# A change to a kernel

A Trainium2 kernel in raw Bass for eight cores. Each change is traced through the code before it is run; then its result is given, and at the end why.

## The inputs

The reference program's inputs, by name, type and shape, before any split over the cores:

~~~text
L0_attn_x: float32 [4, 4096, 1024]
L0_attn_ln1_w: float32 [1024]
L0_attn_ln1_b: float32 [1024]
L0_attn_qkv_w: float32 [3072, 1024]
L0_attn_qkv_b: float32 [3072]
L0_attn_proj_w: float32 [1024, 1024]
L0_attn_proj_b: float32 [1024]
L0_attn_ln2_w: float32 [1024]
L0_attn_ln2_b: float32 [1024]
L0_attn_fc1_w: float32 [4096, 1024]
L0_attn_fc1_b: float32 [4096]
L0_attn_fc2_w: float32 [1024, 4096]
L0_attn_fc2_b: float32 [1024]
L0_ffn_w1: float32 [8, 1024, 512]
L0_ffn_b1: float32 [8, 512]
L0_ffn_w2: float32 [8, 512, 1024]
L0_ffn_b2: float32 [8, 1024]
L0_ffn_centroids: float32 [8, 1024]
L0_ffn_w_route: float32 [8, 1024]
L0_c: float32 [4, 1024]
L0_wmod: float32 [1024, 6144]
~~~

## The kernel

This version passes the check below. Parts that the changes do not touch are left out, as marked.

~~~python
import numpy as np
import ml_dtypes
import concourse.bass as bass
import concourse.mybir as mybir
from concourse.bass_utils import run_bass_kernel_spmd
F32 = mybir.dt.float32
BF16 = mybir.dt.bfloat16
U32 = mybir.dt.uint32
AF = mybir.ActivationFunctionType
ALU = mybir.AluOpType
AX = mybir.AxisListType
ts = bass.ts
D = 1024
TOK = 128
NT_OWN = 16
# ... lines 16 to 19 left out
NEXP = 8
DEXP = 512
EPS = 1e-5
NT_A = 12
# ... lines 24 to 29 stand in the diff
class Sem:
    def __init__(self, h):
# ... lines 32 to 34 left out
    def bump(self, k=1):
        self.n += k
        return (self, k)
class Emitter:
# ... lines 39 to 42 left out
    def wait(self, eng, sem, val):
        if val > 0:
            self.on(eng, lambda e, s=sem.h, v=val: e.wait_ge(s, v))
    def op(self, eng, fn, inc=None):
        if inc is None:
            self.on(eng, fn)
        else:
            sem, k = inc
            self.on(eng, lambda e, f=fn, s=sem.h, kk=k: f(e).then_inc(s, kk))
class Arena:
    def __init__(self, nc, base, top):
        b0 = (base + 31) & ~31
        nbytes = ((top - b0) // 32) * 32
        big = nc.alloc_sbuf_tensor_at("arena", [128, nbytes], mybir.dt.uint8,
                                      offset=b0)
        self.views = {d: big.bitcast(d).ap() for d in (F32, BF16, U32)}
# ... lines 59 to 61 left out
    def alloc(self, name, shape, dtype):
        esz = 2 if dtype == BF16 else 4
        elems = int(np.prod(shape[1:]))
        off = (self.off + 31) & ~31
        assert off + elems * esz <= self.top, (
            f"SBUF arena overflow: {name} {elems * esz}B at {off}")
# ... lines 68 to 73 stand in the diff
        return nc.dram_tensor(name, list(shape), dtype, kind="ExternalInput").ap()
    x_ext = din("x_ext", [NT_EXT * TOK, D])
    wqkvT = din("wqkvT", [D, 3 * D])
    wprojT = din("wprojT", [D, D])
    wfc1T = din("wfc1T", [D, DFF])
    wfc2T = din("wfc2T", [DFF, D])
    w1_in = din("w1_in", [NEXP, D, DEXP])
    w2_in = din("w2_in", [NEXP, DEXP, D])
    wmod = din("wmod", [D, 6 * D])
    wrouteT = din("wrouteT", [D, NEXP])
    cent_in = din("cent_in", [NEXP, D])
    b2_in = din("b2_in", [NEXP, D])
    qkvb_fm = din("qkvb_fm", [128, 24])
    projb_row = din("projb_row", [1, D])
    fc1b_fm_in = din("fc1b_fm_in", [128, 32])
    fc2b_row = din("fc2b_row", [1, D])
    b1_row = din("b1_row", [1, NEXP * DEXP])
    ln1_fm = din("ln1_fm", [128, 16])
    ln2_fm = din("ln2_fm", [128, 16])
# ... lines 93 to 98 stand in the diff
    ident32_in = din("ident32_in", [128, 128])
    def scr(name, shape, dtype=F32):
        return nc.dram_tensor(name, list(shape), dtype, kind="Internal").ap()
    s_h = scr("s_h", [NT_OWN, TOK, D])
    s_x1 = scr("s_x1", [NT_OWN, TOK, D])
# ... lines 104 to 113 stand in the diff
    ones32 = sb("ones32", [1, 128], F32)
    ident_bf = sb("ident_bf", [128, 128], BF16)
    ident32 = sb("ident32", [128, 128], F32)
    b2_bf = sb("b2_bf", [NEXP, D], BF16)
# ... lines 118 to 121 left out
    def rs(i):
        return repl[:, i * D:(i + 1) * D]
    A = Arena(nc, nc.sbuf_base, nc.sbuf_top)
# ... lines 125 to 128 left out
    def bf(i):
        if i < 4:
            return pairs_ps[i // 2].ap()[:, (i % 2) * 512:(i % 2) * 512 + 512]
        return banks[i - 4].ap()
    def bb(i):
        if i < 4:
            return pairs_ps[i // 2].bitcast(BF16).ap()[
                :, (i % 2) * 1024:(i % 2) * 1024 + 1024]
        return banks[i - 4].bitcast(BF16).ap()
    E = Emitter()
    sem_stack = []
    def _alloc_sem(name):
        cm = nc.semaphore(name)
        h = cm.__enter__()
        sem_stack.append(cm)
# ... lines 144 to 152 left out
    def barrier():
        for eng in ENGS:
            E.op(eng, lambda e: e.drain(), inc=BAR.bump())
        tgt = BAR.n
        for eng in ENGS:
            E.wait(eng, BAR, tgt)
# ... lines 159 to 161 left out
    def need(eng, *toks):
        for tk in toks:
            if tk is None or had.get((eng, id(tk[0])), 0) >= tk[1]:
                continue
            had[(eng, id(tk[0]))] = tk[1]
            E.wait(eng, tk[0], tk[1])
    def run(eng, fn, *toks):
        need(eng, *toks)
        E.op(eng, fn, inc=ES[eng].bump())
        return (ES[eng], ES[eng].n)
# ... lines 172 to 174 left out
    def move(eng, dst, src, sem, *toks):
        need(eng, *toks)
        E.op(eng, lambda e: e.dma_start(dst, src), inc=sem.bump(16))
        return (sem, sem.n)
# ... lines 179 to 202 left out
    def v3(a, n):
        return a.rearrange("p (c w) -> p c w", c=n)
# ... lines 205 to 207 left out
    A.off = A.base
# ... lines 209 to 214 left out
    A.off = off_k
    wmod_a = A.alloc("wmod_a", [128, 8 * 2048], BF16)
    A.off = off_k2
# ... lines 218 to 224 left out
    A.off = off_h
# ... lines 226 to 228 left out
    A.off = off_p
    Pb = [A.alloc(f"Pb{i}", [128, 2 * WIN], BF16) for i in range(2)]
    pT = [A.alloc(f"pT{i}", [128, 2 * WIN], BF16) for i in range(2)]
    ao = A.alloc("ao", [128, D], BF16)
# ... lines 233 to 239 stand in the diff
    stx = [A.alloc(f"stx{i}", [128, 16], F32) for i in range(2)]
    sth = [A.alloc(f"sth{i}", [128, 16], F32) for i in range(2)]
# ... lines 242 to 245 left out
    cfm = A.alloc("cfm", [128, 8], F32)
    wr_st = A.alloc("wr_st", [128, 64], F32)
# ... lines 248 to 254 stand in the diff
    qT3 = v3(qT, 8)
    vR3 = v3(vR, 8)
    aT3 = [v3(a, 8) for a in aT]
    wm3 = v3(wmod_a, 8)
    cb3 = v3(cbc, 8)
# ... lines 260 to 262 left out
    dsem = {n: _alloc_sem(f"d_{n}") for n in (
# ... lines 264 to 266 left out
    T_c = move("sync", cfm[:, :], c_fm[:, :], dsem["c"])
    T_ln1 = move("sync", lnfm[:, :], ln1_fm[:, :], dsem["ln1"])
    T_qkbin = move("sync", qkb[:, :], qkvb_fm[:, :], dsem["qkb"])
    move("sync", ident_bf[:, :], ident_bf_in[:, :], dsem["id"])
    T_id = move("sync", ident32[:, :], ident32_in[:, :], dsem["id"])
    T_xl, T_a, T_hst, T_hrdy, T_tr = {}, {}, {}, {}, {}
    def load_x(e):
        T_xl[e] = move("sync", xr[e % 3][:, :], x_ext[ts(e, 128), :],
                       dsem[f"x{e % 3}"], T_a.get(e - 3), T_hst.get(e - 3))
# ... lines 276 to 278 left out
    move("sync", v3(wr_st, 8), wr_src, dsem["cen"])
    T_cen = move("sync", cent[:, :], cent_in[:, :], dsem["cen"])
    T_wm = [move("gpsimd", wm3[:, 2 * i:2 * i + 2, :],
                 wmod_s[:, 2 * i:2 * i + 2, 0:2048], dsem[f"wm{i}"])
# ... lines 283 to 285 left out
    for nm in ("K", "V", "Q"):
        T_w[nm] = move("gpsimd", wq3[:, :, COL[nm]:COL[nm] + 1024],
                       wqkv_s[:, :, COL[nm]:COL[nm] + 1024], dsem["w" + nm])
    T_wp = move("gpsimd", wp3, wproj_s, dsem["wP"])
    T_pb = move("gpsimd", projb_bf[0:1, :], projb_row[0:1, :], dsem["pb"])
    T_mk = move("gpsimd", mask_bf[0:1, :], maskrow[0:1, :], dsem["mk"])
    T_b2 = move("gpsimd", b2_bf[:, :], b2_in[:, :], dsem["b2"])
# ... lines 293 to 336 left out
    def ln_parts(e):
# ... lines 338 to 351 left out
        def p4():
            if 1 <= e <= 16:
                T_hst[e] = move("sync", s_h[e - 1, :, :], x[:, :],
                                dsem[f"sh{e % 3}"], T_hrdy[e])
# ... lines 356 to 378 left out
    def qk_unit(g, kind, m):
# ... lines 380 to 388 left out
        tk = mms(bf(FB[i])[:, 0:n],
                 [(wq3[:, k, c:c + 128], aT3[g % 2][:, k, lo * 128:hi * 128])
                  for k in range(8)], fdone[i], T_ws[kind],
                 *[T_aT[t0 + j] for j in range(lo, hi)])
        def evac():
            ring, dst = (8, qT3) if kind == "Q" else (12, kT3)
            p0 = ((t0 + lo) % ring) * 128
            fdone[i] = run("scalar", lambda en: en.activation(
                dst[:, m, p0:p0 + n], bf(FB[i])[:, 0:n], AF.Identity,
                bias=qkb[:, c // 128:c // 128 + 1],
                scale=QSCALE if kind == "Q" else 1.0), tk, T_wb[kind])
# ... lines 400 to 405 left out
        tk = mms(bf(FB[i])[:, :],
                 [(aT3[g % 2][:, k, ts(e % 4, 128)],
                   wq3[:, k, 2048 + n * 512:2048 + n * 512 + 512])
                  for k in range(8)], fdone[i], T_ws["V"], T_aT[e])
# ... lines 410 to 514 left out
    def proj_unit(e, n):
# ... lines 516 to 518 left out
        tk = mms(bf(FB[i])[:, :],
                 [(aoT[e % 2][:, ts(k, 128)], wp3[:, k, ts(n, 512)])
                  for k in range(8)]
                 + [(ones_bf[0:1, 0:128], c1_bf[0:1, ts(n, 512)])],
                 fdone[i], T_aoT[e], T_wp, T_c1)
        if n == 1:
            T_pj[e] = tk
        def evac():
# ... lines 527 to 529 left out
            if n == 1:
                T_x1st[t] = move("sync", s_x1[t, :, :], h2[t % 2][:, :],
                                 dsem[f"s1{t % 2}"], T_x1[t])
        return evac
    def load_h(t):
        T_h2l[t] = move("sync", h2[t % 2][:, :], s_h[t, :, :],
                        dsem[f"h{t % 2}"], T_hst[t + 1], T_x1st.get(t - 2))
# ... lines 537 to 562 left out
    tk = run("scalar", lambda e: e.activation(
        cssq[0:8, :], cent[0:8, :], AF.Square, accum_out=css[0:8, 0:1]), T_cen)
    tk = run("gpsimd", lambda e: e.tensor_scalar(
        css[0:8, 1:2], css[0:8, 0:1], 1e-24, None, ALU.max), tk)
    tk = run("gpsimd", lambda e: e.tensor_tensor(
        css[0:8, 0:1], css[0:8, 1:2], nhalf[0:8, :], ALU.pow), tk, T_nhalf)
    tk = run("vector", lambda e: e.tensor_scalar(
        cnorm_bf[0:8, :], cent[0:8, :], css[0:8, 0:1], None, ALU.mult), tk)
# ... lines 571 to 578 left out
    def load_mod(i):
        T_mld[i] = move("gpsimd", wq4, wmod_s[:, :, 2048 + 256 * i:2304 + 256 * i],
                        dsem["wq"], T_mq.get(i - 1))
    def clamp(g, tmp, tok):
        tk = run("vector", lambda e: e.scalar_tensor_tensor(
            tmp, g, -1.0, g, ALU.mult, ALU.max), tok)
        tk = run("vector", lambda e: e.tensor_scalar(
            tmp, tmp, 0.25, None, ALU.max), tk)
        tk = run("vector", lambda e: e.tensor_scalar(
            g, g, 0.0, 2.0, ALU.is_ge, ALU.mult), tk)
        return run("vector", lambda e: e.scalar_tensor_tensor(
            g, g, -1.0, tmp, ALU.add, ALU.mult), tk)
    def mod_unit(i):
# ... lines 592 to 600 left out
        def evac():
# ... lines 602 to 604 left out
            if j in (0, 3):
                tk = clamp(g, mrow[0:1, 256:512], tk)
# ... lines 607 to 621 stand in the diff
    lnq = []
    wins = {0: (1, 2, 14), 16: (2, 3, 30), 48: (3, 4, 30), 80: (4, None, 30)}
    left = 1
    first_q = 0
    for p in range(0, NP + 6):
# ... lines 627 to 644 left out
        if p % 8 == 2 and p // 8 < NT_OWN:
# ... lines 646 to 648 left out
        if 0 <= t < NT_OWN:
            k = (p - 10) % 8
            if k == 0:
                evs.append(ao_unit(t + 1))
            elif k in (1, 2):
# ... lines 654 to 661 stand in the diff
                if len(evs) == 2:
                    for ev in evs:
                        ev()
                    evs = []
                evs.append(queue.pop(0)())
# ... lines 667 to 669 left out
        for _ in range(nl):
# ... lines 671 to 677 left out
    for n in ("s10", "s11", "sh0", "sh1", "sh2", "mr", "z"):
        need("sync", (dsem[n], dsem[n].n))
    barrier()
    A.off = A.base
    lg_all = A.alloc("lg_all", [128, NT_OWN * 8], F32)
    mk_all = A.alloc("mk_all", [128, NT_OWN * 16], F32)
    vm_all = A.alloc("vm_all", [128, NT_OWN * 8], F32)
    idx_all = A.alloc("idx_all", [128, NT_OWN * 2], U32)
# ... lines 686 to 691 left out
    x1r = [A.alloc(f"x1r{i}", [128, D], F32) for i in range(4)]
    xres = [A.alloc(f"xres{i}", [128, D], F32) for i in range(2)]
# ... lines 694 to 700 stand in the diff
    fc2b_bf = A.alloc("fc2b_bf", [1, D], BF16)
    lnfm2 = A.alloc("lnfm2", [128, 16], F32)
# ... lines 703 to 707 left out
    mskb = A.alloc("mskb", [128, 8], BF16)
    rows = A.alloc("rows", [128, 8], F32)
# ... lines 710 to 715 stand in the diff
    wfc1_s = wfc1T.rearrange("(k p) f -> p k f", p=128)
# ... lines 717 to 723 stand in the diff
    CAP = (CAP_A, CAP_B)
    bound = {}
    def set_bounds(e):
        for h in range(2):
# ... lines 728 to 733 stand in the diff
    T_m1, T_res, T_s2, T_s2st, T_u, T_h2 = {}, {}, {}, {}, {}, {}
    T_h2st, T_sc2, T_h2t, T_h2e, T_sq, T_lg = {}, {}, {}, {}, {}, {}
    T_lgd, T_pos, T_posd, T_msk, T_idx, T_macc = {}, {}, {}, {}, {}, {}
    def load_x1(t):
        T_m1[t] = move("sync", x1r[t % 4][:, :], s_x1[t, :, :],
                       msem[f"x{t % 4}"], T_s2st.get(t - 4), T_u.get(t - 4))
    def load_res(t):
        T_res[t] = move("sync", xres[t % 2][:, :], x_ext[ts(t + 1, 128), :],
                        msem[f"r{t % 2}x"], T_s2.get(t - 2))
    load_x1(0)
    load_x1(1)
    T_ln2 = move("sync", lnfm2[:, :], ln2_fm[:, :], msem["ln"])
    T_fb = move("sync", fc1b_fm[:, :], fc1b_fm_in[:, :], msem["fb"])
    for t in (2, 3):
        load_x1(t)
    T_row = [move("sync", rs(i), wide(j), msem[f"r{i}"])
             for i, j in ((0, 2), (1, 1), (2, 0))]
# ... lines 751 to 756 stand in the diff
        T_f1[q] = move("gpsimd", wf1[:, :, ts(q, 512)], wfc1_s[:, :, ts(q, 512)],
                       msem[f"f1{q}"])
        T_f2[q] = move("gpsimd", wf2[:, ts(q, 4), :], wfc2_s[:, ts(q, 4), :],
                       msem[f"f2{q}"])
        if q == 3:
            T_f2b = move("gpsimd", fc2b_bf[0:1, :], fc2b_row[0:1, :],
                         msem["f2b"])
# ... lines 764 to 785 left out
        tk = {}
# ... lines 787 to 829 left out
    def take_out(g):
        for lt in range(2):
            t = 2 * g + lt
            for n in range(2):
                T_pa[(t, n)] = run("vector", lambda e, lt=lt, n=n, t=t:
                                   e.tensor_tensor(
                                       x1r[t % 4][:, ts(n, 512)],
                                       bf(4 + 2 * lt + n)[:, :],
                                       x1r[t % 4][:, ts(n, 512)], ALU.add),
                                   T_2o[t], T_zb[t])
    def out_parts(t):
        y, st, hb = x1r[t % 4], sty_[t % 2], h2b[t % 2]
        tk = {}
        def p1():
            tk["a"] = run("vector", lambda e: e.tensor_tensor(
                y[:, :], y[:, :], rs(2), ALU.mult), T_pa[(t, 1)], T_row[2])
        def p2():
# ... lines 847 to 854 stand in the diff
            tk["s"] = ln_stats(y, st, T_s2[t])
            tk["r"] = ln_rstd(st, st[:, 14:15], tk["s"])
        def p4():
            T_u[t] = run("vector", lambda e: e.scalar_tensor_tensor(
                rs(3), y[:, :], st[:, 12:13], rs(0), ALU.subtract, ALU.mult),
                tk["s"], T_row[0])
        def p5():
            T_h2[t] = run("vector", lambda e: e.scalar_tensor_tensor(
                hb[:, :], rs(3), st[:, 14:15], rs(1), ALU.mult, ALU.add),
                T_u[t], tk["r"], T_row[1], T_h2st.get(t - 2),
                *T_sc2.get(t - 2, ()), T_h2t.get(t - 2), T_sq.get(t - 2))
            T_h2st[t] = move("sync", s_h2[t, :, :], hb[:, :],
                             msem[f"sh{t % 2}"], T_h2[t])
            if t + 4 < NT_OWN:
                load_x1(t + 4)
        return [p1, p2, p3, p4, p5]
    def route_parts(t):
        hb, rn, h = h2b[t % 2], rin[t % 2], 0 if t < NT_A else 1
# ... lines 873 to 878 stand in the diff
                sqj[:, :], hb[:, :], AF.Square, accum_out=rn[:, 0:1]), T_h2[t],
                T_sq.get(t - 1))
            T_h2t[t] = transposes(bb(0), hb, 8, T_h2[t], bk0[0])
        def p2():
            bk0[0] = T_h2e[t] = run("vector", lambda e: e.tensor_copy(
                h2T[:, :], bb(0)[:, :]), T_h2t[t], T_lg.get(t - 1))
# ... lines 885 to 893 left out
        def p4():
            tk["r"] = run("vector", lambda e: e.tensor_scalar(
                rows[:, :], bf(1)[:, 0:8], rn[:, 2:3], None, ALU.mult),
                T_lg[t], tk["rn"])
            T_lgd[t] = run("vector", lambda e: e.tensor_tensor(
                lg, bf(1)[:, 8:16], rows[:, :], ALU.add), tk["r"])
            tk["v"] = run("vector", lambda e: e.max(vm, lg), T_lgd[t])
            tk["m1"] = run("vector", lambda e: e.tensor_scalar(
                mk[:, 0:8], lg, vm[:, 0:1], None, ALU.is_ge), tk["v"])
            T_msk[t] = run("vector", lambda e: e.tensor_scalar(
                mskb[:, :], lg, vm[:, 1:2], None, ALU.is_ge), tk["v"],
                T_pos.get(t - 1))
# ... lines 906 to 911 stand in the diff
                T_msk[t], T_tri, T_lgd[t])
            T_pos[t] = run("tensor", lambda e: e.matmul(
                bf(1)[:, 16:24], onesq[:, :], macc[h][:, :], start=False,
                stop=True), T_macc[h], T_onesq)
        def p6():
            run("vector", lambda e: e.tensor_scalar(
                past[:, :], bf(1)[:, 16:24], float(CAP[h]), 2 * FAR, ALU.is_ge,
                ALU.mult), T_pos[t])
            tk["w"] = T_posd[t] = run("vector", lambda e: e.tensor_tensor(
                rows[:, :], bf(1)[:, 16:24], base_c[:, ts(h, 8)], ALU.add),
                T_pos[t], T_bc, T_lgd[t])
            tk["w"] = run("vector", lambda e: e.tensor_tensor(
                rows[:, :], rows[:, :], past[:, :], ALU.add), tk["w"])
            T_macc[h] = run("vector", lambda e: e.tensor_tensor(
                macc[h][:, :], macc[h][:, :], mskb[:, :], ALU.add), T_pos[t])
            r = rows[:, :]
            r2 = bass.AP(r.tensor, r.offset, [[r.ap[0][0], 128], [0, 2], [1, 8]])
            tk["p"] = run("vector", lambda e: e.tensor_tensor(
                v3(prod, 2), v3(mk, 2), r2, ALU.mult), tk["w"], tk["m2"])
            tk["q"] = run("vector", lambda e: e.reduce_sum(
                pick[:, :], v3(prod, 2), axis=AX.X), tk["p"])
            tk["s"] = run("vector", lambda e: e.tensor_scalar(
                pick[:, :], pick[:, :], FAR, None, ALU.subtract), tk["q"])
# ... lines 935 to 948 stand in the diff
    for t in range(2):
        for f in prep_parts(t):
# ... lines 951 to 975 left out
    for n in ["sh0", "sh1"] + [f"s{i}" for i in range(4)]:
        need("sync", (msem[n], msem[n].n))
    for n in [f"g{i}" for i in range(4)]:
        need("gpsimd", (msem[n], msem[n].n))
    barrier()
    A.off = off_r
# ... lines 982 to 997 stand in the diff
    bad_bf = A.alloc("bad_bf", [128, 1], BF16)
    flag = A.alloc("flag", [1, 1], U32)
    w13 = v3(w1_bf, 64)
    w23 = v3(w2_bf, 32)
    xT3 = v3(xT, 8)
    hT3 = v3(hT, 4)
    w1_s = w1_in.rearrange("e (k p) f -> e p k f", p=128)
    w2_s = w2_in.rearrange("e (k p) f -> e p k f", p=128)
# ... lines 1006 to 1020 stand in the diff
        for j in range(-(-CAP[h] // 128)):
            TILES.append((i, j, e * CAP[h] + j * 128))
# ... lines 1023 to 1034 stand in the diff
    T_gb = move("sync", rs(0), wide(3), esem["gb"])
    for e_ in range(NEXP):
        c = ident_bf[0:8, e_:e_ + 1]
# ... lines 1038 to 1055 stand in the diff
        bad[:, 0:1], nsel[:, :], AX.X, ALU.max), tk)
    for h in range(2):
        tk = run("tensor", lambda e, h=h: e.matmul(
            bf(3)[:, ts(h, 8)], onesq[:, :], macc[h][:, :], start=True,
            stop=True))
    for h in range(2):
        tk2 = run("vector", lambda e, h=h: e.tensor_scalar(
            cnt[:, ts(h, 8)], bf(3)[:, ts(h, 8)], float(CAP[h]) - 1.0, None,
            ALU.subtract), tk)
    T_cnt = tk2
    tk = run("vector", lambda e: e.tensor_reduce(
        bad[:, 1:2], cnt[:, :], AX.X, ALU.max), tk2)
    tk = run("vector", lambda e: e.tensor_reduce(
        bad[:, 2:3], bad[:, 0:2], AX.X, ALU.max), tk, T_n)
    tk = run("vector", lambda e: e.tensor_scalar(
        bad_bf[:, :], bad[:, 2:3], 1.5, None, ALU.is_ge), tk)
    tk = run("tensor", lambda e: e.matmul(
        bf(3)[0:1, 16:17], bad_bf[:, :], onesq[:, 0:1], start=True, stop=True),
        tk)
    T_flag = run("vector", lambda e: e.tensor_copy(flag[0:1, :],
                                                   bf(3)[0:1, 16:17]), tk)
# ... lines 1077 to 1085 stand in the diff
        h, ex = ITEMS[i]
        w = CAP[h]
        nt = -(-w // 128)
        u = 4 * i + m
        T_f1[(i, m)] = mms(bf(2 + u % 2)[:, 0:w],
                           [(w13[:, ex * 8 + k, ts(m, 128)], xT3[:, k, 0:w])
                            for k in range(8)],
                           T_g.get(u - 2), T_e1[ex], T_flag,
                           *[T_xe[first[i] + j] for j in range(nt)])
        T_g[u] = run("scalar", lambda e: e.activation(
            hT3[:, m, 0:w], bf(2 + u % 2)[:, 0:w], AF.Gelu,
            bias=b1fm[:, 4 * ex + m:4 * ex + m + 1]), T_f1[(i, m)], T_b1,
            T_f2.get(first[i] - 1))
    def second_mm(n):
        i, j, r0 = TILES[n]
# ... lines 1101 to 1158 stand in the diff
        for n in nxt.get(i + 1, ()):
# ... lines 1160 to 1187 stand in the diff
    A.off = off_e
    hrow = [A.alloc(f"hrow{i}", [128, D], BF16) for i in range(2)]
# ... lines 1190 to 1193 left out
    b1r = A.alloc("b1r", [1, NEXP * DEXP], BF16)
    gx = [A.alloc(f"gx{i}", [128, 8 * NT_OWN], F32) for i in range(2)]
    gs = A.alloc("gs", [128, 2 * NT_OWN], F32)
    gTb = A.alloc("gTb", [8, NT_OWN * TOK], BF16)
    yd = A.alloc("yd", [128, D], F32)
    sd = A.alloc("sd", [128, D], F32)
    assert A.off <= off_f
    fsem = {n: _alloc_sem(f"f_{n}") for n in ("b1", "h0", "h1", "s", "o")}
    T_fb1 = move("gpsimd", b1r[0:1, :], b1_row[0:1, :], fsem["b1"])
# ... lines 1203 to 1208 stand in the diff
             tk)
    tk2 = run("vector", lambda e: e.tensor_tensor(m3, l3, over(v1), ALU.is_ge))
    tk = run("vector", lambda e: e.tensor_tensor(
        gx[0][:, :], gx[0][:, :], gx[1][:, :], ALU.mult), tk, tk2)
    tk = run("vector", lambda e: e.reduce_sum(gs[:, 0:16], x3, axis=AX.X), tk)
    tk = run("vector", lambda e: e.reciprocal(gs[:, 16:32], gs[:, 0:16]), tk)
    T_gd = run("vector", lambda e: e.tensor_tensor(
        x3, x3, over(gs[:, 16:32]), ALU.mult), tk)
    prev = None
    for t in range(NT_OWN):
        tk = run("tensor", lambda e, t=t: e.transpose(
            bf(0)[0:8, 0:128], gx[0][:, ts(t, 8)], ident32[:, :]), T_gd, prev)
# ... lines 1221 to 1223 left out
    f_t, f_e, f_o, f_ost, f_tt = {}, {}, {}, {}, {}
    tok_he = tok_g = tok_gt = tok_tt = tok_te = tok_y = None
    for t in range(NT_OWN):
        tk = move("sync", hrow[t % 2][:, :], s_h2[t, :, :], fsem[f"h{t % 2}"],
                  f_tt.get(t - 2))
        T_sd = move("sync", sd[:, :], s_s2[t, :, :], fsem["s"], f_ost.get(t - 1))
# ... lines 1230 to 1232 left out
        for ex in range(NEXP):
# ... lines 1234 to 1247 left out
            for nn in range(2):
                for k in range(4):
                    tk = run("tensor", lambda e, k=k, nn=nn, ex=ex: e.matmul(
                        bf(4 + nn)[:, :], tTd[:, ts(k, 128)],
                        w23[:, ex * 4 + k, ts(nn, 512)],
                        start=(ex == 0 and k == 0), stop=False), tok_te, tok_y)
            f_e[(t, ex)] = tk
        for nn in range(2):
            f_o[t] = run("tensor", lambda e, nn=nn, t=t: e.matmul(
                bf(4 + nn)[:, :], gTb[0:8, ts(t, 128)], b2_bf[0:8, ts(nn, 512)],
                start=False, stop=True))
        for nn in range(2):
            tok_y = run("vector", lambda e, nn=nn: e.tensor_tensor(
                yd[:, ts(nn, 512)], bf(4 + nn)[:, :], rs(0)[:, ts(nn, 512)],
# ... lines 1262 to 1268 stand in the diff
    def last_part(eng):
        need(eng, T_flag)
        def fn(e):
            reg = e.alloc_register(f"flag_{eng}")
            e.reg_load(reg, flag[0:1, 0:1])
            with e.If_ne(reg, 0):
                for f in general[eng]:
                    f(e)
        E.on(eng, fn)
    for eng in ENGS:
        last_part(eng)
# ... lines 1280 to 1285 stand in the diff
        "wqkvT": np.ascontiguousarray(np.asarray(inputs["L0_attn_qkv_w"], f32).T),
        "wprojT": np.ascontiguousarray(np.asarray(inputs["L0_attn_proj_w"], f32).T),
        "wfc1T": np.ascontiguousarray(np.asarray(inputs["L0_attn_fc1_w"], f32).T),
        "wfc2T": np.ascontiguousarray(np.asarray(inputs["L0_attn_fc2_w"], f32).T),
        "w1_in": np.ascontiguousarray(np.asarray(inputs["L0_ffn_w1"], f32)),
        "w2_in": np.ascontiguousarray(np.asarray(inputs["L0_ffn_w2"], f32)),
        "wmod": np.ascontiguousarray(np.asarray(inputs["L0_wmod"], f32)),
        "wrouteT": np.ascontiguousarray(
            np.asarray(inputs["L0_ffn_w_route"], f32).T),
        "cent_in": np.ascontiguousarray(
            np.asarray(inputs["L0_ffn_centroids"], f32)),
        "b2_in": np.ascontiguousarray(np.asarray(inputs["L0_ffn_b2"], f32)),
# ... lines 1298 to 1300 left out
        "fc1b_fm_in": np.ascontiguousarray(
            np.asarray(inputs["L0_attn_fc1_b"], f32).reshape(32, 128).T),
        "fc2b_row": np.asarray(inputs["L0_attn_fc2_b"], f32)[None, :].copy(),
        "b1_row": np.asarray(inputs["L0_ffn_b1"], f32).reshape(1, -1).copy(),
        "ln1_fm": np.ascontiguousarray(np.concatenate([
            np.asarray(inputs["L0_attn_ln1_w"], f32).reshape(8, 128),
            np.asarray(inputs["L0_attn_ln1_b"], f32).reshape(8, 128)]).T),
        "ln2_fm": np.ascontiguousarray(np.concatenate([
            np.asarray(inputs["L0_attn_ln2_w"], f32).reshape(8, 128),
            np.asarray(inputs["L0_attn_ln2_b"], f32).reshape(8, 128)]).T),
        "b1_fm_in": np.ascontiguousarray(
            np.asarray(inputs["L0_ffn_b1"], f32).reshape(32, 128).T),
        "tri_in": np.triu(np.ones((128, 128)), 1).astype(ml_dtypes.bfloat16),
# ... lines 1314 to 1319 stand in the diff
    in_maps = []
    for core in range(8):
        b = core // 2
        half = core % 2
        s0 = half * 2048
        ext = np.zeros((NT_EXT * TOK, D), f32)
# ... lines 1326 to 1346 left out
def kernel(**inputs):
    in_maps = _stage_inputs(inputs)
    nc = _get_program()
    res = run_bass_kernel_spmd(nc, in_maps, core_ids=list(range(8)))
    out = np.zeros((4, 4096, 1024), np.float32)
# ... lines 1352 to 1357 stand in the diff
~~~

## The check

Each version is built for the chip and then run in the instruction-level simulator with its race detector on. The run must end, and the outputs must be finite and agree with the reference within bounds. A version can fail by a data race, a semaphore race, a deadlock, NaN or inf, wrong values, a read of memory that it has not written, or a refusal by the build. The simulator fills memory that was never written with NaN and refuses most reads of bytes that still belong to an earlier tile.

## Change 1, to the kernel above

~~~diff
--- before.py
+++ after.py
@@ -24,6 +24,8 @@
 CAP_A = 512
 CAP_B = 192
 FAR = 1e6
+NT_ALL = NT_OWN + 4
+ROWW = D // 2 + 9
 INV_D = 1.0 / D
 QSCALE = 0.125
 ENGS = ("sync", "tensor", "vector", "scalar", "gpsimd")
@@ -68,6 +70,12 @@
         c0 = off // esz
         self.off = off + elems * esz
         return self.views[dtype][0:shape[0], c0:c0 + elems]
+    def again(self, a, dtype):
+        esz = 2 if a.dtype == BF16 else 4
+        to = 2 if dtype == BF16 else 4
+        c0 = a.offset % a.ap[0][0]
+        n = a.ap[1][1]
+        return self.views[dtype][0:a.ap[0][1], c0 * esz // to:(c0 + n) * esz // to]
 def build_program():
     nc = bass.Bass("TRN2", target_bir_lowering=False, detect_race_conditions=False)
     def din(name, shape, dtype=F32):
@@ -93,6 +101,9 @@
     b1_fm_in = din("b1_fm_in", [128, 32])
     tri_in = din("tri_in", [128, 128], BF16)
     base_in = din("base_in", [128, 16])
+    tid_in = din("tid_in", [128, 16])
+    spare_a = din("spare_a", [NEXP * CAP_A, 9], U32)
+    spare_b = din("spare_b", [NEXP * CAP_B + 64, 9], U32)
     c_fm = din("c_fm", [128, 8])
     maskrow = din("maskrow", [1, 2 * WIN])
     ident_bf_in = din("ident_bf_in", [128, 128], BF16)
@@ -104,10 +115,9 @@
     s_s2 = scr("s_s2", [NT_OWN, TOK, D])
     s_modrow = scr("s_modrow", [1, 4 * D])
     s_h2 = scr("s_h2", [NT_OWN, TOK, D], BF16)
-    s_xs = [scr("s_xsa", [NEXP * CAP_A, D], BF16),
-            scr("s_xsb", [NEXP * CAP_B + 64, D], BF16)]
-    s_ys = [scr("s_ysa", [NEXP * CAP_A, D]), scr("s_ysb", [NEXP * CAP_B, D])]
-    y_out = nc.dram_tensor("y", [NT_OWN, TOK, D], F32, kind="ExternalOutput").ap()
+    s_xs = [scr("s_xsa", [NEXP * CAP_A, ROWW], U32),
+            scr("s_xsb", [NEXP * CAP_B + 64, ROWW], U32)]
+    y_out = nc.dram_tensor("y", [NT_ALL * TOK, D], F32, kind="ExternalOutput").ap()
     def sb(name, shape, dtype):
         return nc.alloc_sbuf_tensor(name, list(shape), dtype).ap()
     ones_bf = sb("ones_bf", [1, 128], BF16)
@@ -233,7 +243,7 @@
     aoT = [A.alloc(f"aoT{i}", [128, D], BF16) for i in range(2)]
     mask_bf = A.alloc("mask_bf", [1, 2 * WIN], BF16)
     c1_bf = A.alloc("c1_bf", [1, D], BF16)
-    projb_bf = A.alloc("projb_bf", [1, D], BF16)
+    projb_bf = aoT[0][0:1, :]
     ssum = [A.alloc(f"ssum{i}", [128, HEADS], F32) for i in range(2)]
     rrec = [A.alloc(f"rrec{i}", [128, HEADS], F32) for i in range(2)]
     nmax = [A.alloc(f"nmax{i}", [128, 2], F32) for i in range(2)]
@@ -248,7 +258,7 @@
     css = A.alloc("css", [8, 2], F32)
     wmod_q = A.alloc("wmod_q", [128, 8 * 256], BF16)
     mrow = A.alloc("mrow", [1, 2 * 256], F32)
-    zrow = A.alloc("zrow", [128, 256], BF16)
+    zrow = A.alloc("zrow", [128, ROWW], U32)
     wq3 = v3(wqkv_bf, 8)
     wp3 = v3(wproj_bf, 8)
     kT3 = v3(kT, 8)
@@ -607,15 +617,30 @@
             T_mrow[i] = move("sync", s_modrow[0:1, ts(i, 256)], g, dsem["mr"], tk)
         return evac
     load_mod(0)
-    T_z = run("vector", lambda e: e.memset(zrow[:, :], 0.0))
-    zr = zrow[:, :]
-    def zero(i):
-        x = s_xs[i // 8]
-        x = x.rearrange("r (a b) -> (r a) b", b=256).rearrange(
-            "(p n) b -> p n b", p=128)
-        n, i = (16, i) if i < 8 else (25, i - 8)
-        src = bass.AP(zr.tensor, zr.offset, [[zr.ap[0][0], 128], [0, n], [1, 256]])
-        move("scalar", x[:, ts(i, n), :], src, dsem["z"], T_z)
+    T_z = run("vector", lambda e: e.memset(A.again(zrow, F32)[:, :], 0.0))
+    T_zero = []
+    def fill(i):
+        if i < 6:
+            x = s_xs[0] if i < 4 else s_xs[1]
+            n, np_ = (8, 128) if i < 4 else (25, 32)
+            k = i if i < 4 else i - 4
+            x = x[k * n * np_:(k + 1) * n * np_, :].rearrange(
+                "(p n) c -> p n c", n=n)
+            zr = zrow[0:np_, :]
+            src = bass.AP(zr.tensor, zr.offset,
+                          [[zr.ap[0][0], np_], [0, n], [1, ROWW]])
+        else:
+            k = i - 6
+            x = y_out[(NT_OWN + 2 * k) * 128:(NT_OWN + 2 * k + 2) * 128, :]
+            x = x.rearrange("(p n) (a c) -> p (n a) c", n=2, a=2)
+            zr = A.again(zrow, F32)
+            src = bass.AP(zr.tensor, zr.offset,
+                          [[zr.ap[0][0], 128], [0, 4], [1, D // 2]])
+        T_zero.append(move("scalar", x, src, dsem["z"], T_z))
+        if i == 7:
+            for h in range(2):
+                move("scalar", s_xs[h][:, D // 2:ROWW], (spare_a, spare_b)[h][:, :],
+                     dsem["z"], T_zero[-1])
     s_pair(0)
     softmax_pair(0)
     queue = []
@@ -654,8 +679,8 @@
                 evs.append(proj_unit(t + 1, k - 1))
         if p % 8 == 4 and p < NP:
             evs.append(mod_unit(p // 8))
-        if p % 8 == 6 and p // 8 < 10:
-            zero(p // 8)
+        if p % 8 == 6 and p // 8 < 8:
+            fill(p // 8)
         nu = -(-len(queue) // max(1, left))
         for _ in range(min(nu, 2)):
             if queue:
@@ -694,7 +719,9 @@
     zb = A.alloc("zb", [128, D], BF16)
     zT = [A.alloc(f"zT{i}", [128, 8 * 256], BF16) for i in range(2)]
     tT = [A.alloc(f"tT{i}", [128, 256], BF16) for i in range(4)]
-    h2b = [A.alloc(f"h2b{i}", [128, D], BF16) for i in range(2)]
+    h2u = [A.alloc(f"h2u{i}", [128, ROWW], U32) for i in range(2)]
+    h2b = [A.again(h, BF16)[:, 0:D] for h in h2u]
+    h2tail = [A.again(h, F32)[:, D // 2:ROWW] for h in h2u]
     h2T = A.alloc("h2T", [128, D], BF16)
     sqj = A.alloc("sqj", [128, D], BF16)
     fc1b_fm = A.alloc("fc1b_fm", [128, 32], F32)
@@ -710,6 +737,8 @@
     past = A.alloc("past", [128, 8], F32)
     prod = A.alloc("prod", [128, 16], F32)
     pick = A.alloc("pick", [128, 2], F32)
+    tid = A.alloc("tid", [128, NT_OWN], F32)
+    garg = [A.alloc(f"garg{i}", [128, 16], F32) for i in range(2)]
     wf1 = v3(wfc1_bf, 8)
     wf2 = v3(wfc2_bf, 32)
     zT3 = [v3(z, 8) for z in zT]
@@ -717,7 +746,7 @@
     wfc2_s = wfc2T.rearrange("(k p) f -> p k f", p=128)
     msem = {n: _alloc_sem(f"m_{n}") for n in (
         [f"f1{i}" for i in range(8)] + [f"f2{i}" for i in range(8)]
-        + ["fb", "f2b", "ln", "tr", "bc", "r0", "r1", "r2"]
+        + ["fb", "f2b", "ln", "tr", "bc", "ti", "r0", "r1", "r2"]
         + [f"x{i}" for i in range(4)] + [f"r{i}x" for i in range(2)]
         + [f"s{i}" for i in range(4)] + ["sh0", "sh1"]
         + [f"g{i}" for i in range(4)])}
@@ -728,6 +757,9 @@
             reg = e.alloc_register(f"bound{h}")
             e.reg_mov(reg, NEXP * CAP[h] - 1)
             bound[h] = e.snap(reg)
+        reg = e.alloc_register("bound2")
+        e.reg_mov(reg, NT_ALL * TOK - 1)
+        bound[2] = e.snap(reg)
     E.on("gpsimd", set_bounds)
     def wide(j):
         return bass.AP(s_modrow.tensor, j * D, [[0, 128], [1, D]])
@@ -751,6 +783,7 @@
     for t in (0, 1):
         load_res(t)
     T_tri = move("sync", tri[:, :], tri_in[:, :], msem["tr"])
+    T_ti = move("sync", tid[:, :], tid_in[:, :], msem["ti"])
     T_bc = move("sync", base_c[:, :], base_in[:, :], msem["bc"])
     T_f1, T_f2 = {}, {}
     for q in range(8):
@@ -847,8 +880,9 @@
             T_s2[t] = run("vector", lambda e: e.tensor_tensor(
                 y[:, :], y[:, :], xres[t % 2][:, :], ALU.add), tk["a"],
                 T_res[t])
-            T_s2st[t] = move("sync", s_s2[t, :, :], y[:, :], msem[f"s{t % 4}"],
-                             T_s2[t])
+            move("sync", s_s2[t, :, :], y[:, :], msem[f"s{t % 4}"], T_s2[t])
+            T_s2st[t] = move("sync", y_out[ts(t, 128), :], y[:, :],
+                             msem[f"s{t % 4}"], T_s2[t])
             if t + 2 < NT_OWN:
                 load_res(t + 2)
         def p3():
@@ -873,6 +907,7 @@
         lg = lg_all[:, ts(t, 8)]
         vm = vm_all[:, ts(t, 8)]
         mk = mk_all[:, ts(t, 16)]
+        ga, tail = garg[t % 2], h2tail[t % 2]
         tk = {}
         def p1():
             T_sq[t] = run("scalar", lambda e: e.activation(
@@ -906,6 +941,15 @@
             tk["m2"] = run("vector", lambda e: e.tensor_tensor(
                 mk[:, 8:16], mskb[:, :], mk[:, 0:8], ALU.subtract),
                 tk["m1"], T_msk[t])
+            tk["gs"] = run("vector", lambda e: e.tensor_tensor(
+                ga[:, 8:9], vm[:, 0:1], vm[:, 1:2], ALU.add), tk["v"])
+            gs = ga[:, 8:9]
+            tk["ga"] = run("vector", lambda e: e.scalar_tensor_tensor(
+                ga[:, 0:8], lg, 2.0, bass.AP(gs.tensor, gs.offset,
+                                             [[gs.ap[0][0], 128], [0, 8]]),
+                ALU.mult, ALU.subtract), tk["gs"])
+            tk["th"] = run("scalar", lambda e: e.activation(
+                ga[:, 0:8], ga[:, 0:8], AF.Tanh, scale=0.5), tk["ga"])
         def p5():
             quiet("tensor", lambda e: e.matmul(
                 bf(1)[:, 16:24], tri[:, :], mskb[:, :], start=True, stop=False),
@@ -935,14 +979,19 @@
             T_idx[t] = run("vector", lambda e: e.scalar_tensor_tensor(
                 idx_all[:, ts(t, 2)], pick[:, :], -1.0, pick[:, :], ALU.mult,
                 ALU.max), tk["s"])
+            tk["g1"] = run("vector", lambda e: e.tensor_scalar(
+                tail[:, 1:9], ga[:, 0:8], 0.5, 0.5, ALU.mult, ALU.add),
+                tk["th"], *T_sc2.get(t - 2, ()))
+            tk["g2"] = run("vector", lambda e: e.tensor_copy(
+                tail[:, 0:1], tid[:, t:t + 1]), T_ti)
             T_sc2[t] = []
             for j in range(2):
-                need("gpsimd", T_idx[t], T_h2[t])
+                need("gpsimd", T_idx[t], T_h2[t], tk["g2"])
                 sem = msem[f"g{2 * (t % 2) + j}"]
                 E.op("gpsimd", lambda e, j=j: e.indirect_dma_start(
                     s_xs[h][:, :], bass.IndirectOffsetOnAxis(
                         ap=idx_all[:, 2 * t + j:2 * t + j + 1], axis=0),
-                    hb[:, :], None, bounds_check=bound[h],
+                    h2u[t % 2][:, :], None, bounds_check=bound[h],
                     oob_is_err=False), inc=sem.bump(16))
                 T_sc2[t].append((sem, sem.n))
         return [p1, p2, p3, p4, p5, p6]
@@ -982,16 +1031,17 @@
     w1_bf = A.alloc("w1_bf", [128, NEXP * 8 * DEXP], BF16)
     w2_bf = A.alloc("w2_bf", [128, NEXP * 4 * D], BF16)
     off_e = A.off
-    xs = [A.alloc(f"xs{i}", [128, D], BF16) for i in range(8)]
+    xsu = [A.alloc(f"xs{i}", [128, ROWW], U32) for i in range(8)]
+    xs = [A.again(x, BF16)[:, 0:D] for x in xsu]
+    xtail = [A.again(x, F32)[:, D // 2:ROWW] for x in xsu]
     xT = A.alloc("xT", [128, 8 * 512], BF16)
     hT = A.alloc("hT", [128, 4 * 512], BF16)
-    yo = [A.alloc(f"yo{i}", [128, D], F32) for i in range(3)]
-    g1b = [A.alloc(f"g1b{i}", [128, D], F32) for i in range(2)]
+    yo = [A.alloc(f"yo{i}", [128, D], F32) for i in range(5)]
     off_f = A.off
-    g2b = [A.alloc("g2b", [128, D], F32), rs(3)]
     sel_bf = A.alloc("sel_bf", [8, 8 * 128], BF16)
     b1fm = A.alloc("b1fm", [128, 32], F32)
-    gt = A.alloc("gt", [128, 3 * NT_OWN], F32)
+    gate = A.alloc("gate", [128, 16], F32)
+    place = A.alloc("place", [128, 16], U32)
     nsel = A.alloc("nsel", [128, 32], F32)
     cnt = A.alloc("cnt", [128, 16], F32)
     bad = A.alloc("bad", [128, 4], F32)
@@ -1006,15 +1056,11 @@
     esem = {n: _alloc_sem(f"e_{n}") for n in (
         [f"w1{i}" for i in range(8)] + [f"w2{i}" for i in range(8)]
         + ["b1", "gb"] + [f"xs{i}" for i in range(8)]
-        + [f"yo{i}" for i in range(3)] + [f"ga{i}" for i in range(2)]
-        + [f"gb{i}" for i in range(2)] + [f"s{i}" for i in range(2)]
-        + [f"o{i}" for i in range(2)])}
+        + [f"yo{i}" for i in range(5)])}
     T_e1, T_e2 = {}, {}
     for e_ in range(NEXP):
         T_e1[e_] = move("gpsimd", w13[:, ts(e_, 8), :], w1_s[e_], esem[f"w1{e_}"])
         T_e2[e_] = move("gpsimd", w23[:, ts(e_, 4), :], w2_s[e_], esem[f"w2{e_}"])
-    for g in g1b + g2b:
-        T_g0 = run("gpsimd", lambda e, g=g: e.memset(g[:, :], 0.0))
     ITEMS = [(h, e) for h in range(2) for e in range(NEXP)]
     TILES = []
     for i, (h, e) in enumerate(ITEMS):
@@ -1023,12 +1069,13 @@
     first = {}
     for n, (i, j, r0) in enumerate(TILES):
         first.setdefault(i, n)
-    T_xsl, T_xt, T_xe, T_f1, T_g, T_f2, T_fa, T_fv, T_yst = (
-        {}, {}, {}, {}, {}, {}, {}, {}, {})
+    T_xsl, T_xt, T_xe, T_f1, T_g, T_f2, T_fv, T_add, T_gate, T_place = (
+        {}, {}, {}, {}, {}, {}, {}, {}, {}, {})
     def load_xs(n):
         i, j, r0 = TILES[n]
-        T_xsl[n] = move("sync", xs[n % 8][:, :], s_xs[ITEMS[i][0]][r0:r0 + 128, :],
-                        esem[f"xs{n % 8}"], T_xt.get(n - 8))
+        T_xsl[n] = move("sync", xsu[n % 8][:, :], s_xs[ITEMS[i][0]][r0:r0 + 128, :],
+                        esem[f"xs{n % 8}"], T_xt.get(n - 8), T_gate.get(n - 8),
+                        T_place.get(n - 8))
     for n in range(8):
         load_xs(n)
     T_b1 = move("sync", b1fm[:, :], b1_fm_in[:, :], esem["b1"])
@@ -1038,18 +1085,6 @@
         T_sel = run("vector", lambda e, e_=e_, c=c: e.tensor_copy(
             sel_bf[0:8, ts(e_, 128)],
             bass.AP(c.tensor, c.offset, [[c.ap[0][0], 8], [0, 128]])))
-    va = vm_all[:, :]
-    v0 = bass.AP(va.tensor, va.offset, [[va.ap[0][0], 128], [8, 16]])
-    v1 = bass.AP(va.tensor, va.offset + 1, [[va.ap[0][0], 128], [8, 16]])
-    tk = run("vector", lambda e: e.tensor_tensor(
-        gt[:, 32:48], v1, v0, ALU.subtract))
-    tk = T_gx = run("scalar", lambda e: e.activation(
-        gt[:, 16:32], gt[:, 32:48], AF.Exp), tk)
-    tk = run("vector", lambda e: e.tensor_scalar(
-        gt[:, 32:48], gt[:, 16:32], 1.0, None, ALU.add), tk)
-    tk = run("vector", lambda e: e.reciprocal(gt[:, 0:16], gt[:, 32:48]), tk)
-    T_gt = run("vector", lambda e: e.tensor_tensor(
-        gt[:, 16:32], gt[:, 16:32], gt[:, 0:16], ALU.mult), tk)
     tk = run("vector", lambda e: e.reduce_sum(nsel[:, :], v3(mk_all, 32),
                                               axis=AX.X))
     T_n = run("vector", lambda e: e.tensor_reduce(
@@ -1077,9 +1112,15 @@
     def turn(n):
         i, j, r0 = TILES[n]
         T_xt[n] = transposes(bb(n % 2), xs[n % 8], 8, T_xsl[n], T_xe.get(n - 2))
-        T_xe[n] = run("vector", lambda e: e.tensor_copy(
-            xT3[:, :, ts(j, 128)], v3(bb(n % 2), 8)), T_xt[n],
+        T_xe[n] = run("scalar", lambda e: e.activation(
+            xT3[:, :, ts(j, 128)], v3(bb(n % 2), 8), AF.Copy), T_xt[n],
             T_f1.get((i - 1, 3)))
+        ex, s = ITEMS[i][1], n % 16
+        T_gate[n] = run("vector", lambda e: e.tensor_copy(
+            gate[:, s:s + 1], xtail[n % 8][:, 1 + ex:2 + ex]), T_xsl[n],
+            T_fv.get(n - 16))
+        T_place[n] = run("gpsimd", lambda e: e.tensor_copy(
+            place[:, s:s + 1], xtail[n % 8][:, 0:1]), T_xsl[n], T_add.get(n - 16))
         if n + 8 < len(TILES):
             load_xs(n + 8)
     def first_mm(i, m):
@@ -1101,58 +1142,31 @@
         h, ex = ITEMS[i]
         w = min(128, CAP[h] - j * 128)
         b = 4 + 2 * (n % 2)
+        s = n % 16
         for nn in range(2):
             T_f2[n] = mms(bf(b + nn)[0:w, :],
                           [(hT3[:, m, j * 128:j * 128 + w],
                             w23[:, ex * 4 + m, ts(nn, 512)]) for m in range(4)]
                           + [(sel_bf[0:8, ex * 128:ex * 128 + w],
                               b2_bf[0:8, ts(nn, 512)])],
-                          T_fa.get(n - 2), T_fv.get(n - 2), T_g[4 * i + 3],
-                          T_e2[ex], T_sel)
-            if nn == 0:
-                T_fa[n] = run("scalar", lambda e: e.activation(
-                    yo[n % 3][0:w, 0:512], bf(b)[0:w, :], AF.Copy), T_f2[n],
-                    T_yst.get(n - 3))
-            else:
-                T_fv[n] = run("vector", lambda e: e.tensor_copy(
-                    yo[n % 3][0:w, 512:1024], bf(b + 1)[0:w, :]), T_f2[n],
-                    T_yst.get(n - 3))
-        T_yst[n] = move("sync", s_ys[h][r0:r0 + w, :], yo[n % 3][0:w, :],
-                        esem[f"yo{n % 3}"], T_fa[n], T_fv[n])
-    T_ga, T_gb2, T_s2l, T_o, T_ost, T_a1, T_a2 = {}, {}, {}, {}, {}, {}, {}
-    s2b = [rs(1), rs(2)]
-    def fetch(t):
-        h = 0 if t < NT_A else 1
-        lastn = (len(TILES) if h else first[8]) - 1
-        stores = [T_yst[lastn - k] for k in range(3)]
-        for j, (buf, sem, into) in enumerate(((g1b, "ga", T_ga), (g2b, "gb", T_gb2))):
-            need("gpsimd", *stores, T_a2.get(t - 2), T_o.get(t - 2), T_g0)
-            s = esem[f"{sem}{t % 2}"]
-            E.op("gpsimd", lambda e, j=j, buf=buf: e.indirect_dma_start(
-                buf[t % 2][:, :], None, s_ys[h][:, :], bass.IndirectOffsetOnAxis(
-                    ap=idx_all[:, 2 * t + j:2 * t + j + 1], axis=0),
-                bounds_check=bound[h], oob_is_err=False),
-                inc=s.bump(16))
-            into[t] = (s, s.n)
-        T_s2l[t] = move("sync", s2b[t % 2], s_s2[t, :, :], esem[f"s{t % 2}"],
-                        T_ost.get(t - 2))
-    def combine(t):
-        a, b, s = g1b[t % 2], g2b[t % 2], s2b[t % 2]
-        T_a1[t] = run("scalar", lambda e: e.activation(
-            a[:, :], a[:, :], AF.Copy, scale=gt[:, t:t + 1]), T_ga[t], T_gt)
-        T_a2[t] = run("vector", lambda e: e.scalar_tensor_tensor(
-            a[:, :], b[:, :], gt[:, 16 + t:17 + t], a[:, :], ALU.mult, ALU.add),
-            T_a1[t], T_gb2[t])
-        tk = run("vector", lambda e: e.tensor_tensor(
-            a[:, :], a[:, :], rs(0), ALU.mult), T_a2[t], T_gb)
-        T_o[t] = run("vector", lambda e: e.tensor_tensor(
-            s, a[:, :], s, ALU.add), tk, T_s2l[t])
-        T_ost[t] = move("sync", y_out[t, :, :], s, esem[f"o{t % 2}"], T_o[t])
+                          T_fv.get(n - 2), T_g[4 * i + 3], T_e2[ex], T_sel)
+            T_fv[n] = run("vector", lambda e, nn=nn: e.scalar_tensor_tensor(
+                yo[n % 5][0:w, ts(nn, 512)], bf(b + nn)[0:w, :],
+                gate[0:w, s:s + 1], rs(0)[0:w, ts(nn, 512)], ALU.mult, ALU.mult),
+                T_f2[n], T_add.get(n - 5), T_gate[n], T_gb)
+        before = [T_add[k] for k in nxt.get(i - 1, ())]
+        need("gpsimd", T_fv[n], T_place[n], *before)
+        sem = esem[f"yo{n % 5}"]
+        E.op("gpsimd", lambda e: e.indirect_dma_start(
+            y_out[:, :], bass.IndirectOffsetOnAxis(
+                ap=place[0:w, s:s + 1], axis=0),
+            yo[n % 5][0:w, :], None, bounds_check=bound[2], oob_is_err=True,
+            compute_op=ALU.add), inc=sem.bump(16))
+        T_add[n] = (sem, sem.n)
     NI = len(ITEMS)
     nxt = {i: [n for n, x in enumerate(TILES) if x[0] == i] for i in range(NI)}
     for n in nxt[0]:
         turn(n)
-    done_t = 0
     for i in range(NI):
         for m in range(4):
             first_mm(i, m)
@@ -1160,28 +1174,8 @@
             turn(n)
         for n in nxt[i]:
             second_mm(n)
-        if i == 8:
-            fetch(0)
-            fetch(1)
-        if i >= 9:
-            for _ in range(2):
-                if done_t < NT_A:
-                    combine(done_t)
-                    if done_t + 2 < NT_A:
-                        fetch(done_t + 2)
-                    done_t += 1
-    for t in range(done_t, NT_A):
-        combine(t)
-        if t + 2 < NT_A:
-            fetch(t + 2)
-    fetch(NT_A)
-    fetch(NT_A + 1)
-    for t in range(NT_A, NT_OWN):
-        combine(t)
-        if t + 2 < NT_OWN:
-            fetch(t + 2)
-    for i in range(2):
-        need("sync", (esem[f"o{i}"], esem[f"o{i}"].n))
+    for i in range(5):
+        need("gpsimd", (esem[f"yo{i}"], esem[f"yo{i}"].n))
     usual = E.streams
     E.streams = {e: [] for e in ENGS}
     barrier()
@@ -1203,6 +1197,9 @@
     def over(a):
         return bass.AP(a.tensor, a.offset, [[a.ap[0][0], 128], [a.ap[1][0], 16],
                                             [0, 8]])
+    va = vm_all[:, :]
+    v0 = bass.AP(va.tensor, va.offset, [[va.ap[0][0], 128], [8, 16]])
+    v1 = bass.AP(va.tensor, va.offset + 1, [[va.ap[0][0], 128], [8, 16]])
     l3, x3, m3 = v3(lg_all, 16), v3(gx[0], 16), v3(gx[1], 16)
     tk = run("vector", lambda e: e.tensor_tensor(x3, l3, over(v0), ALU.subtract))
     tk = run("scalar", lambda e: e.activation(gx[0][:, :], gx[0][:, :], AF.Exp),
@@ -1262,7 +1259,7 @@
                 ALU.mult), f_o[t], f_ost.get(t - 1))
         tk = run("vector", lambda e: e.tensor_tensor(
             yd[:, :], yd[:, :], sd[:, :], ALU.add), tok_y, T_sd)
-        f_ost[t] = move("sync", y_out[t, :, :], yd[:, :], fsem["o"], tk)
+        f_ost[t] = move("sync", y_out[ts(t, 128), :], yd[:, :], fsem["o"], tk)
     need("sync", f_ost[NT_OWN - 1])
     general = E.streams
     E.streams = usual
@@ -1280,6 +1277,10 @@
     return finalize()
 def _stage_inputs(inputs):
     f32 = np.float32
+    def spare(n, cap):
+        out = np.zeros((n, 9), f32)
+        out[:, 0] = NT_OWN * TOK + np.arange(n) % cap
+        return out.view(np.uint32)
     x = np.asarray(inputs["L0_attn_x"], f32)
     c = np.asarray(inputs["L0_c"], f32)
     shared = {
@@ -1314,6 +1315,9 @@
         "base_in": np.tile(np.concatenate([
             np.arange(8) * CAP_A, np.arange(8) * CAP_B]).astype(f32) + FAR,
             (128, 1)),
+        "tid_in": (np.arange(128)[:, None] + 128 * np.arange(16)).astype(f32),
+        "spare_a": spare(NEXP * CAP_A, CAP_A),
+        "spare_b": spare(NEXP * CAP_B + 64, CAP_B),
         "ident_bf_in": np.eye(128, dtype=ml_dtypes.bfloat16),
         "ident32_in": np.eye(128, dtype=f32),
     }
@@ -1352,6 +1356,6 @@
     for core in range(8):
         b = core // 2
         half = core % 2
-        y = np.asarray(res.results[core]["y"]).reshape(2048, 1024)
+        y = np.asarray(res.results[core]["y"]).reshape(-1, 1024)[:2048]
         out[b, half * 2048:(half + 1) * 2048] = y
     return out
~~~

### Trace

1. Hunks in the diff's order.
- Constants: `NT_ALL` = 20, `ROWW` = 521.
- `Arena.again`: views the same bytes under another dtype.
- Inputs: `tid_in`, `spare_a` [4096, 9], `spare_b` [1600, 9].
- DRAM: `s_xs` becomes U32 rows of 521, `s_ys` goes, `y_out` becomes [2560, 1024].
- `projb_bf` becomes row 0 of `aoT[0]`. `zrow` becomes [128, 521] U32.
- `fill` replaces `zero` on semaphore `z`.
- `h2u`, `h2tail`, `tid`, `garg`, semaphore `ti` and register `bound2` are added.
- `out_parts` p2 stores twice on `s{t%4}`. Routing p4 and p6 add the gates, and the scatter moves `h2u`.
- Expert phase: `xsu`, five `yo`, `gate`, `place`; the old gate block and memsets go.
- `turn` evacuates on ScalarE and copies gate and place. `second_mm` scales and scatter-adds; fetch and combine go.
- The overflow path and host staging are adapted.

2. `again` on `h2u`: U32 and F32 are 4 bytes, so the F32 view keeps its columns. The BF16 view is c0·2 to (c0+521)·2, 1042 columns, and `[:, 0:D]` takes the first 2048 bytes. The tail is F32 columns 512 to 520: one id and eight gates. The parts meet without overlap.

3. `projb_bf`: can a write of `aoT[0]` precede its read? The read feeds `T_c1`, whose lines are left out. `ao_unit(t + 1)` starts at p=10 with e=1, which is slot 1; slot 0 is first due for e=2 at p=18. At p=11 `proj_unit(1,0)` makes TensorE wait on `T_c1`. Transposes for e=2 would come later on that queue, and the Trainium skill's TensorE page says matmuls start and complete in program order. An evacuation that waits on those transposes is thereby after `T_c1`. The ao lines themselves are left out; nothing printed contradicts this.

4. `fill`: i=0..3 covers 4·8·128 = 4096 rows. i=4,5 covers 2·25·32 = 1600 rows. i=6,7 covers y rows 2048–2303 and 2304–2559; `(n a)` has strides 1024 and 512, counts 2 and 2, so it merges to stride 512, count 4. The source is 512 of 521 zeroed floats. `T_z` covers all 521 columns.
The spare columns overwrite bytes just zeroed. `T_zero[-1]` is (z, 128), which eight DMAs of 16 reach only when all have landed. The spare copies are issued after that wait on the same queue, so they cannot help meet it. They bring z to 160, which sync awaits before the barrier. The write-after-write is ordered.

5. Space in phase one: `zrow` grows from 512 to 2084 bytes while the 2048-byte `projb_bf` goes. Phase two grows by about 320 bytes; its total cannot be formed from the printed lines. Expert phase: `xsu` +512, `yo` +8192, `g1b` −8192, `g2b` −4096, so it shrinks overall. `off_f` moves up 512, which only helps `assert A.off <= off_f`.

6. Two stores on `s{t%4}`: does `T_s2st` cover both? t=0 gives 16 then 32, and the token is 32. `load_x1(4)` waits 32 before replacing `x1r[0]`, so t=4's increments cannot mix with it. t=12 ends at 128. The end of the phase waits all four semaphores, then the barrier. All 2048 token rows of `y_out` are present before any add.

7. Gates: `ga` = 2·lg − (v0+v1), tanh with scale 0.5, then 0.5·x+0.5, which is sigmoid(2lg − v0 − v1). For the top expert that is sigmoid(v0−v1), for the second sigmoid(v1−v0), the two-way softmax. `gs` waits on `tk["v"]`, `ga` on `gs`, tanh on `ga`, `g1` on tanh. Reuse at t+2: VectorE waited on tanh(t) in `g1`(t), and before it rewrites `ga` at t+2 it waits on its own later `tk["v"]` and `gs`, whose counts cover `g1`(t)'s read. Slot `t % 2` is safe.

8. Tail and scatter: `g1` waits on `T_sc2.get(t - 2, ())`, both old scatters of this buffer; `g2` follows on VectorE and waits on `T_ti`. The scatter waits on `g2`, whose semaphore count includes `g1`. `T_h2` covers the other 512 words. U32 to U32 needs no cast. No unwritten word is read.

9. `turn`: ScalarE reads BF16 from PSUM, which the Trainium skill's PSUM page permits, and writes SBUF. TensorE's reuse of banks 0 and 1 waits on `T_xe.get(n - 2)`, now a ScalarE token. `T_f1.get((i - 1, 3))` protects `xT`. GpSimd reads an SBUF float and writes U32; ids up to 2559 are exact. `load_xs(n+8)` waits on transpose, gate and place of n, all set just before the call. Initial loads have negative keys and need no wait.

10. Slots `n % 16`: there are 32+16 = 48 tiles. At n=16 (item 4, turned in step 3), `T_add.get(0)` exists from step 0. At n=47 (item 15, step 14), tile 31 belongs to item 7. So the lookups find their tokens rather than silently giving None.

11. `second_mm`: one PSUM input, one SBUF input and a pointer scalar on VectorE are legal, with a float32 output in SBUF. Dropping `T_fa` is right since VectorE now evacuates both banks and `T_fv[n]` ends as the second half's token. TensorE waits on `T_fv.get(n - 2)` for banks 4–7. `yo[n % 5]` waits on `T_add.get(n - 5)`.

12. Can accumulates meet on one row? The Trainium skill's DMA page warns that one of two unordered accumulates to the same bytes is lost, and that an index repeated in one DMA loses an addend. Within an expert, token ids are distinct and spares are 2048 + r % cap, distinct across that expert's rows. For CAP_B the second tile uses w=64, so rows borrowed from the next expert are not added. Between experts, `before` holds item i−1's tokens, and GpSimd waits on them before issuing item i. Item i−1 had waited on i−2, so the chain reaches all earlier items, including 7 to 8. No collision remains.

13. Does the Pool queue close a cycle? Step i: places of i+1, then adds of i. Places of i+1 need loads whose predecessors (n−8) were consumed in earlier steps. Adds of i need `T_fv`, which needs `T_add(n-5)`: for n=4i+3 that is 4i−2, item i−1, already issued earlier on Pool. VectorE's gate copies for i+1 need only loads and old tokens. Every edge points backward.

14. Bounds and data: the largest index 2559 equals `bound[2]`, set on GpSimd before use. Unused rows hold zero activations, zero gates and a spare id, so they add finite zeros to zeroed rows. `spare_b` covers all 1600 rows.

15. Removed block: `gt`, `g1b`, `g2b` and `T_gt` have no printed use left, and `v0`/`v1` are re-created before `over(v0)`. Final adds are awaited by GpSimd on `yo0..4` before the overflow branch, which would rewrite `y_out` after its barrier. The host takes the first 2048 rows.

16. The riskiest new access is the scatter-add into `y_out`; `need("gpsimd", T_fv[n], T_place[n], *before)` closes it. The residual doubt is the hidden reader of `projb_bf`, the hidden phase-two total and the builder's handling of the accumulate form. No fault follows from the printed lines, so the forecast is a pass.

Verdict before the run: it passes the check (chance of passing: 81 in 100).

### Result

The version passed the check. It also gave the right result on a Trainium2 chip.

## Why change 1 passed

A near version failed with a semaphore race:

~~~text
SemaphoreRace: Activation (I-17547) waits for semaphore $133 d_z >= 16, which can be met by Activation (I-17164) (incremented it to 16) and also by Activation (I-17546) (incremented it to 128): on hardware the wait may pass after either.
~~~

From that version to this one:

~~~diff
--- before.py
+++ after.py
@@ -641,5 +641,5 @@
             for h in range(2):
                 move("scalar", s_xs[h][:, D // 2:ROWW], (spare_a, spare_b)[h][:, :],
-                     dsem["z"], *T_zero)
+                     dsem["z"], T_zero[-1])
     s_pair(0)
     softmax_pair(0)
~~~

The place that could most easily break is `fill(7)`, where two spare copies overwrite columns `D // 2:ROWW` of rows that earlier DMAs zeroed. All of them share semaphore `z`, and each adds 16. The passing line waits on `T_zero[-1]`, the token of the eighth fill, whose value is 8·16 = 128. Only all eight complete DMAs give 128, and the spare copies are issued behind that wait, so no other increment can meet it. Both later copies then take `z` to 160, which sync awaits before the barrier.

The near version passed `*T_zero` instead. `need` walks the tokens in order and emits a wait for each value it has not yet recorded, so the first is `d_z >= 16`. By then all eight fills have been issued with nothing ordering them on `z`. The message names that wait, I-17547, which may be met by I-17164 (to 16) or by I-17546 (to 128): a count of 16 does not say which fill landed. The rule comes from the message; the Trainium skill's DMA page agrees, since DMAs in flight on one semaphore can fill each other's counts.

The scatter-adds are ordered separately: `*before` makes each item wait for the previous item's adds, and within one DMA the ids differ.

The trace in hindsight. The forecast was right. Step 4 decided it: it counts eight DMAs of 16, the wait at 128 and the final 160, and sees that the spare copies cannot help meet that wait. Step 12 closes the other real risk, colliding accumulates. Step 3 rested partly on left-out lines, the reader of `projb_bf` and the evacuation into `aoT`; step 5 could not form the second phase's total. The pass settles the space doubt and that the accumulating scatter is accepted by the build; the chip run gave the right result, and the simulator reported no race on `aoT[0]`.

To carry over. When several DMAs in flight share one semaphore and nothing orders their increments, check that a wait asks for the total of all those issued so far, as the last token does here, rather than for each token's intermediate value.
